# Cross-attention followed by an eight-expert gated feed-forward, both residual

A Trainium2 kernel in Tile, and a series of changes to it. Each change is traced through the code, then its result is given.

The kernel runs attention batch by batch with generators (`attn_group`, `attn_batch`), then an expert feed-forward over two halves of 896 tokens in 128 calls of `step`, each a seven-product Strassen scheme in split float32r. `x1T` holds the normalized tokens of one half; `xs_hi`/`xs_lo` hold its split operands and `cw` the mixing weights that `gather` applies while adding into `acc`. The second half's attention is threaded through the first half's steps: each `offer` advances the first item of `waiting` whose place and kind match. PSUM has eight one-slot tags: `psa` rotates through `tags["list"]`, products use `A`, `B`, `C`, and down projections use `D0` to `D3`. PE, DVE, Activation and Pool run in the order written, and Tile orders accesses between engines by the dependencies of that order.

## The reference

~~~python
import numpy as np
import jax
import jax.numpy as jnp
def _softmax(x, axis=-1):
    return jax.nn.softmax(x, axis=axis)
def _gelu(x):
    return jax.nn.gelu(x, approximate=True)
def _silu(x):
    return jax.nn.silu(x)
def _sigmoid(x):
    return jax.nn.sigmoid(x)
def _layernorm(x, axis=-1, eps=1e-05):
    m = jnp.mean(x, axis=axis, keepdims=True)
    v = jnp.var(x, axis=axis, keepdims=True)
    return (x - m) / jnp.sqrt(v + eps)
def _scatter_add(tgt, idx, src, axis=0):
    return tgt.at[idx].add(src)
def _segment_sum(src, seg, n):
    return jax.ops.segment_sum(src, seg, n)
kernel_name = 'mk_xattn_ffn_d1_seqx_r4_c1189e'
def setup_inputs(seed: int=0):
    np.random.seed(seed)
    _w = jnp.asarray
    def _rec_inputs():
        import jax
        import jax.numpy as jnp
        _rk = jax.random.key(seed)
        x = -0.0003929 + 0.9999 * jax.random.normal(jax.random.fold_in(_rk, 1), (16, 112, 256), jnp.float32)
        _lenS = 112 - jax.random.randint(jax.random.fold_in(_rk, 7), (16,), 0, max(1, 112 // 4) + 1, jnp.int32)
        _lenS2 = 375 - jax.random.randint(jax.random.fold_in(_rk, 8), (16,), 0, max(1, 375 // 4) + 1, jnp.int32)
        _ctx_1024P = jax.random.normal(jax.random.fold_in(_rk, 11), (16, 16, 256), jnp.float32)
        _ctx_1024c = jax.random.dirichlet(jax.random.fold_in(_rk, 511), 0.3 * jnp.ones((16,), jnp.float32), (16, 375))
        _ctx_1024t = jnp.einsum('bsk,bkd->bsd', _ctx_1024c, _ctx_1024P)
        _ctx_1024t = _ctx_1024t * jax.lax.rsqrt(jnp.mean(jnp.square(_ctx_1024t)) + 1e-12) * 0.953939
        ctx_1024 = 2.81802e-05 + 1.00001 * (_ctx_1024t + 0.3 * jax.random.normal(jax.random.fold_in(_rk, 611), (16, 375, 256), jnp.float32))
        return (x, ctx_1024)
    x, ctx_1024 = _rec_inputs()
    def _L0_xattn_setup():
        import jax, jax.numpy as jnp
        import numpy as np
        DIM = 256
        B, TQ, TK = (8, 512, 512)
        key = jax.random.key(seed)
        ks = jax.random.split(key, 8)
        s = 1.0 / np.sqrt(DIM)
        return {'texto': jax.random.normal(ks[0], (B, TQ, DIM), dtype=jnp.float32), 'imagen': jax.random.normal(ks[1], (B, TK, DIM), dtype=jnp.float32), 'Wq': jax.random.normal(ks[2], (DIM, DIM), dtype=jnp.float32) * s, 'bq': jnp.zeros((DIM,), dtype=jnp.float32), 'Wk': jax.random.normal(ks[3], (DIM, DIM), dtype=jnp.float32) * s, 'bk': jnp.zeros((DIM,), dtype=jnp.float32), 'Wv': jax.random.normal(ks[4], (DIM, DIM), dtype=jnp.float32) * s, 'bv': jnp.zeros((DIM,), dtype=jnp.float32)}
    _L0_xattn_all = _L0_xattn_setup()
    _L0_xattn_in = {k: v for k, v in _L0_xattn_all.items() if k in ('Wq', 'bq', 'Wk', 'bk', 'Wv', 'bv')}
    del _L0_xattn_all
    def _L0_ffn_setup():
        import jax, jax.numpy as jnp
        import numpy as np
        B, S, H = (2, 256, 256)
        E, F = (8, 1024)
        GATE_TEMP = 0.1
        key = jax.random.key(seed)
        ks = jax.random.split(key, 6)
        s_h = 1.0 / np.sqrt(H)
        s_f = 1.0 / np.sqrt(F)
        return {'hidden_states': jax.random.normal(ks[0], (B, S, H), dtype=jnp.float32), 'w_router': jax.random.normal(ks[1], (H, E), dtype=jnp.float32) * s_h, 'w_gating': jax.random.normal(ks[2], (H, E), dtype=jnp.float32) * s_h, 'w_gate': jax.random.normal(ks[3], (E, H, F), dtype=jnp.float32) * s_h, 'w_up': jax.random.normal(ks[4], (E, H, F), dtype=jnp.float32) * s_h, 'w_down': jax.random.normal(ks[5], (E, F, H), dtype=jnp.float32) * s_f}
    _L0_ffn_all = _L0_ffn_setup()
    _L0_ffn_in = {k: v for k, v in _L0_ffn_all.items() if k in ('w_router', 'w_gating', 'w_gate', 'w_up', 'w_down')}
    del _L0_ffn_all
    return {'x': x, 'ctx_1024': ctx_1024, 'L0_xattn_Wq': _L0_xattn_in['Wq'], 'L0_xattn_bq': _L0_xattn_in['bq'], 'L0_xattn_Wk': _L0_xattn_in['Wk'], 'L0_xattn_bk': _L0_xattn_in['bk'], 'L0_xattn_Wv': _L0_xattn_in['Wv'], 'L0_xattn_bv': _L0_xattn_in['bv'], 'L0_ffn_w_router': _L0_ffn_in['w_router'], 'L0_ffn_w_gating': _L0_ffn_in['w_gating'], 'L0_ffn_w_gate': _L0_ffn_in['w_gate'], 'L0_ffn_w_up': _L0_ffn_in['w_up'], 'L0_ffn_w_down': _L0_ffn_in['w_down']}
def reference(x, ctx_1024, L0_xattn_Wq, L0_xattn_bq, L0_xattn_Wk, L0_xattn_bk, L0_xattn_Wv, L0_xattn_bv, L0_ffn_w_router, L0_ffn_w_gating, L0_ffn_w_gate, L0_ffn_w_up, L0_ffn_w_down):
    import jax
    import jax.numpy as jnp
    def _L0_xattn_ref(texto, imagen, Wq, bq, Wk, bk, Wv, bv):
        import jax, jax.numpy as jnp
        import numpy as np
        DIM = 256
        B, TQ, TK = (8, 512, 512)
        q = texto @ Wq + bq
        k = imagen @ Wk + bk
        v = imagen @ Wv + bv
        scale = 1.0 / jnp.sqrt(jnp.asarray(texto.shape[-1], dtype=q.dtype))
        scores = jnp.einsum('bqd,bkd->bqk', q, k) * scale
        attn = jax.nn.softmax(scores, axis=-1)
        return jnp.einsum('bqk,bkd->bqd', attn, v)
    def _L0_ffn_ref(hidden_states, w_router, w_gating, w_gate, w_up, w_down):
        import jax, jax.numpy as jnp
        import numpy as np
        B, S, H = (2, 256, 256)
        E, F = (8, 1024)
        GATE_TEMP = 0.1
        x = hidden_states
        router_probs = jax.nn.softmax(jnp.einsum('bsh,he->bse', x, w_router), axis=-1)
        gate_weights = jax.nn.softmax(jnp.einsum('bsh,he->bse', x, w_gating) / GATE_TEMP, axis=-1)
        g = jnp.einsum('bsh,ehf->ebsf', x, w_gate)
        u = jnp.einsum('bsh,ehf->ebsf', x, w_up)
        h = jax.nn.silu(g) * u
        expert_out = jnp.einsum('ebsf,efh->ebsh', h, w_down)
        cw = router_probs * gate_weights
        cw = cw / (jnp.sum(cw, axis=-1, keepdims=True) + 1e-09)
        out = jnp.einsum('ebsh,bse->bsh', expert_out, cw)
        return out
    x = x + _L0_xattn_ref(_layernorm(x, axis=-1), ctx_1024, L0_xattn_Wq, L0_xattn_bq, L0_xattn_Wk, L0_xattn_bk, L0_xattn_Wv, L0_xattn_bv)
    x = x + _L0_ffn_ref(_layernorm(x, axis=-1), L0_ffn_w_router, L0_ffn_w_gating, L0_ffn_w_gate, L0_ffn_w_up, L0_ffn_w_down)
    return x
_drawn_inputs = setup_inputs
def setup_inputs(seed=0):
    import zlib
    import numpy as np
    out = dict(_drawn_inputs(seed))
    spreads = {'L0_xattn_bq': (0.0, 0.312), 'L0_xattn_bk': (0.0, 0.8), 'L0_xattn_bv': (0.0, 0.1)}
    factors = {}
    for name, (base, spread) in spreads.items():
        noise = np.random.default_rng([zlib.crc32(name.encode()), seed]).standard_normal(out[name].shape)
        drawn = base * np.exp(spread * noise) if base else spread * noise
        out[name] = jnp.asarray(drawn.astype(out[name].dtype))
    for name, factor in factors.items():
        out[name] = (out[name] * factor).astype(out[name].dtype)
    return out
~~~

## The kernel

This version passes the check below.

~~~python
from contextlib import ExitStack
import concourse.bass as bass
import concourse.tile as tile
from concourse import mybir
from concourse.masks import make_identity
from concourse._compat import with_exitstack
F32 = mybir.dt.float32
FR = mybir.dt.float32r
AF = mybir.ActivationFunctionType
ALU = mybir.AluOpType
ET = mybir.EngineType
AX = mybir.AxisListType
PSUM = bass.MemoryType.PSUM
X_A11, X_A12, X_A22, X_S1, X_S2, X_S3, X_S4 = range(7)
W_B11, W_B22, W_B21, W_T1, W_T2, W_T3, W_T4 = range(7)
PROD = {
    1: (X_A11, W_B11),
    2: (X_A12, W_B21),
    3: (X_S4, W_B22),
    4: (X_A22, W_T4),
    5: (X_S1, W_T1),
    6: (X_S2, W_T2),
    7: (X_S3, W_T3),
}
@with_exitstack
def kernel_body(
    ctx: ExitStack,
    tc: tile.TileContext,
    x: bass.AP,
    cx: bass.AP,
    Wq: bass.AP,
    bq: bass.AP,
    Wk: bass.AP,
    bk: bass.AP,
    Wv: bass.AP,
    bv: bass.AP,
    w_router: bass.AP,
    w_gating: bass.AP,
    w_gate: bass.AP,
    w_up: bass.AP,
    w_down: bass.AP,
    out: bass.AP,
):
    nc = tc.nc
    P = 128
    B, TQ, D = x.shape
    TK = cx.shape[1]
    E, _, FF = w_gate.shape
    KC = D // P
    NJ = FF // (2 * P)
    NT = B * TQ
    KT = 125
    NK = TK // KT
    G = 4
    GT = G * TQ
    NH = 2
    HT = NT // NH
    HB = B // NH
    N = HT // 2
    NTT = HT // P
    SCALE = 1.0 / 16.0
    EPS = 1e-5
    out_f = out.rearrange("b t d -> (b t) d")
    cpool = ctx.enter_context(tc.tile_pool(name="const", bufs=1))
    fpool = ctx.enter_context(tc.tile_pool(name="ffn", bufs=2))
    apool = ctx.enter_context(tc.tile_pool(name="attn", bufs=2))
    spool = ctx.enter_context(tc.tile_pool(name="small", bufs=3))
    pspool = ctx.enter_context(tc.tile_pool(name="ps", bufs=1, space=PSUM))
    PASSES = ((0, 0), (0, 1), (1, 0))
    def f(t):
        return t.bitcast(F32)
    def psum(tag, name):
        return pspool.tile([P, 512], F32, tag=tag, name=name)
    TAGS_ALL = ["a", "A", "B", "C", "D0", "D1", "D2", "D3"]
    tags = {"list": TAGS_ALL, "n": 0}
    def psa(shape, name):
        t = psum(tags["list"][tags["n"] % len(tags["list"])], name)
        tags["n"] += 1
        n = 1
        for s in shape[1:]:
            n *= s
        v = t[: shape[0], :n]
        if len(shape) == 3:
            v = v.rearrange("p (a b) -> p a b", a=shape[1])
        return v
    zero = fpool.tile([P, 256], F32, tag="y", name="zero", bufs=2)
    nc.vector.memset(zero, 0.0)
    zero = zero.bitcast(mybir.dt.bfloat16)
    ident = cpool.tile([P, P], F32, name="ident")
    make_identity(nc, ident)
    nhalf = cpool.tile([P, G], F32, name="nhalf")
    nc.vector.memset(nhalf, -0.5)
    warm = cpool.tile([P, G], F32, name="warm")
    nc.scalar.activation(warm, nhalf, AF.Exp)
    xs_hi = [cpool.tile([P, N], FR, name=f"xs_hi{i}") for i in range(7)]
    xs_lo = [cpool.tile([P, N], FR, name=f"xs_lo{i}") for i in range(7)]
    x1T = cpool.tile([P, KC, HT], F32, name="x1T")
    acc = [cpool.tile([P, D], F32, name=f"acc{t}") for t in range(NT // P)]
    cw = cpool.tile([P, NT // P, E], F32, name="cw")
    wv_hi = cpool.tile([P, KC, D], FR, name="wv_hi")
    wv_lo = cpool.tile([P, KC, D], FR, name="wv_lo")
    m_sb = cpool.tile([P, KC, D], F32, name="m_sb")
    r_sb = cpool.tile([P, KC], F32, name="r_sb")
    bv_b = cpool.tile([P, D], F32, name="bv_b")
    v_b = cpool.tile([P, D], F32, name="v_b")
    bqk_b = cpool.tile([P, 1], F32, name="bqk_b")
    wr = cpool.tile([P, KC, 2 * E], F32, name="wr")
    xg = {}
    ctxs = {}
    def load_x(g):
        t = apool.tile([TQ, G, D], F32, tag="xg", name=f"xg{g}", bufs=3)
        nc.sync.dma_start(t, x[g * G : (g + 1) * G].rearrange("b t d -> t b d"))
        xg[g] = t
    def load_ctx(b, pool=apool, tag="ctx", bufs=2):
        t = pool.tile([KT, NK, D], F32, tag=tag, name=f"ctx{b}", bufs=bufs)
        nc.sync.dma_start(t, cx[b].rearrange("(c p) d -> p c d", p=KT))
        ctxs[b] = t
    wn = fpool.tile([P, 2, KC, D], F32, tag="hhi", name="wn", bufs=4)
    wT = fpool.tile([P, 2, KC, D], F32, tag="hlo", name="wT", bufs=4)
    bk_c = spool.tile([P, KC], F32, tag="bk_c", name="bk_c", bufs=1)
    b_b = fpool.tile([P, 2, D], F32, tag="dhi", name="b_b", bufs=2)
    bkb = fpool.tile([P, D], F32, tag="y", name="bkb", bufs=2)
    bkb = bkb.rearrange("p (k q) -> p k q", k=KC)
    wv = fpool.tile([P, KC, D], F32, tag="rawd", name="wv", bufs=2)
    def load_weights():
        def row(t, v):
            nc.sync.dma_start(t, v.rearrange("(o d) -> o d", o=1).to_broadcast([P, D]))
        nc.scalar.dma_start(wn[:, 0], Wq.rearrange("(c p) d -> p c d", p=P))
        nc.sync.dma_start(wn[:, 1], Wk.rearrange("(c p) d -> p c d", p=P))
        row(b_b[:, 0], bq)
        with nc.allow_non_contiguous_dma(reason="bias columns"):
            nc.sync.dma_start(bk_c, bk.rearrange("(c p) -> p c", p=P))
        row(b_b[:, 1], bk)
        ctx_early(0)
        ctx_early(1)
        row(bv_b, bv)
        ctx_early(2)
        nc.sync.dma_start(wv, Wv.rearrange("(c p) d -> p c d", p=P))
        ctx_early(3)
        nc.sync.dma_start(wr[:, :, :E], w_router.rearrange("(c p) e -> p c e", p=P))
        nc.sync.dma_start(wr[:, :, E:], w_gating.rearrange("(c p) e -> p c e", p=P))
    def turn_weights():
        for s in range(2):
            for j in range(KC):
                ps = psa([P, D], f"ps_w{s}{j}")
                for i in range(KC):
                    nc.tensor.transpose(
                        ps[:, i * P : (i + 1) * P], wn[:, s, i, j * P : (j + 1) * P], ident
                    )
                nc.scalar.copy(wT[:, s, j, :], ps)
    def join_weights():
        for i in range(KC):
            ps = psa([P, D], f"ps_m{i}")
            for j in range(KC):
                nc.tensor.matmul(
                    ps, wT[:, 0, j, i * P : (i + 1) * P], wT[:, 1, j, :],
                    start=(j == 0), stop=(j == KC - 1),
                )
            nc.scalar.copy(m_sb[:, i, :], ps)
    def join_biases():
        junk = apool.tile([P, D], F32, tag="junk", name="junkb", bufs=1)
        for i in range(KC):
            nc.vector.tensor_tensor_reduce(
                out=junk, in0=wn[:, 1, i, :], in1=b_b[:, 0], scale=1.0, scalar=0.0,
                op0=ALU.mult, op1=ALU.add, accum_out=r_sb[:, i : i + 1],
            )
        nc.vector.tensor_tensor_reduce(
            out=junk, in0=b_b[:, 1], in1=b_b[:, 0], scale=1.0, scalar=0.0,
            op0=ALU.mult, op1=ALU.add, accum_out=bqk_b,
        )
    def join_key_bias():
        ps = psa([P, D], "ps_vb")
        for j in range(KC):
            nc.tensor.matmul(
                ps, bkb[:, j, :], wT[:, 0, j, :], start=(j == 0), stop=(j == KC - 1)
            )
        nc.vector.tensor_copy(v_b, ps)
    qkT = {}
    cs = {}
    def attn_group(g):
        xt = xg[g]
        st = spool.tile([TQ, G, nc.vector.BN_STATS_DIM], F32, tag="st4", name=f"sta{g}", bufs=2)
        mv = spool.tile([TQ, G, nc.vector.BN_AGGR_DIM], F32, tag="mv4", name=f"mva{g}", bufs=2)
        rs = spool.tile([TQ, G], F32, tag="rs4", name=f"rsa{g}", bufs=2)
        for i in range(G):
            if i % 2 == 0:
                yield "rest", 1
            nc.vector.bn_stats(st[:, i, :], xt[:, i, :])
            nc.vector.bn_aggr(mv[:, i, :], st[:, i, :])
        nc.vector.tensor_scalar_add(rs, mv[:, :, 1], EPS)
        nc.gpsimd.tensor_tensor(rs, rs, nhalf[:TQ, :G], op=ALU.pow)
        xn = apool.tile([TQ, G, D], F32, tag="xn", name=f"xn{g}", bufs=1)
        for i in range(G):
            if i % 2 == 0:
                yield "rest", 1
            nc.vector.tensor_scalar(
                xn[:, i, :], xt[:, i, :], mv[:, i, 0:1], rs[:, i : i + 1],
                op0=ALU.subtract, op1=ALU.mult,
            )
            nc.gpsimd.tensor_add(xt[:, i, :], xt[:, i, :], bv_b[:TQ])
        xnT = apool.tile([P, KC, GT], F32, tag="xnT", name=f"xnT{g}", bufs=1)
        c = spool.tile([TQ, G], F32, tag="c", name=f"c{g}", bufs=2)
        junk = apool.tile([TQ, D], F32, tag="junk", name=f"junk{g}", bufs=1)
        for k in range(KC):
            yield "end", None
            ps = psa([P, GT], f"ps_xT{g}_{k}")
            for i in range(G):
                nc.tensor.transpose(
                    ps[:, i * TQ : (i + 1) * TQ], xn[:, i, k * P : (k + 1) * P], ident[:TQ, :TQ]
                )
            nc.scalar.copy(xnT[:, k, :], ps)
        qk = apool.tile([P, KC, GT], F32, tag="qkT", name=f"qkT{g}")
        for m in range(KC):
            yield "end", None
            ps = psa([P, GT], f"ps_qk{g}_{m}")
            for k in range(KC):
                nc.tensor.matmul(
                    ps, m_sb[:, k, m * P : (m + 1) * P], xnT[:, k, :],
                    start=(k == 0), stop=(k == KC - 1),
                )
            nc.scalar.activation(qk[:, m, :], ps, AF.Identity, bias=r_sb[:, m : m + 1])
            for i in range(2 * m, 2 * m + 2):
                nc.vector.tensor_tensor_reduce(
                    out=junk, in0=xn[:, i, :], in1=v_b[:TQ], scale=1.0, scalar=0.0,
                    op0=ALU.mult, op1=ALU.add, accum_out=c[:, i : i + 1],
                )
        nc.vector.tensor_scalar(c, c, bqk_b[:TQ], None, op0=ALU.add)
        cs[g] = c
        qkT[g] = qk
    def attn_batch(b, spread):
        g, i = divmod(b, G)
        ct = ctxs[b]
        if spread:
            t = apool.tile([P, KC, TK], F32, tag="ctT", name=f"ctT{b}", bufs=1)
            ctT = [t[:, k, :] for k in range(KC)]
        else:
            ctT = [tmp("s", f"ctT{b}_{k}", 11)[:, :TK] for k in range(KC)]
        for k in range(KC):
            yield (("end", 1), ("mid", 0))[k]
            ps = psa([P, TK], f"ps_cT{b}_{k}")
            for c in range(NK):
                nc.tensor.transpose(
                    ps[:, c * KT : (c + 1) * KT], ct[:, c, k * P : (k + 1) * P], ident[:KT, :KT]
                )
            if k == 0 or spread:
                nc.scalar.copy(ctT[k], ps)
            else:
                nc.vector.tensor_copy(ctT[k], ps)
        yield "end", 0
        while g not in qkT:
            yield "end", 0
        sc = psa([TQ, TK], f"ps_s{b}")
        for k in range(KC):
            nc.tensor.matmul(
                sc, qkT[g][:, k, i * TQ : (i + 1) * TQ], ctT[k],
                start=(k == 0), stop=(k == KC - 1),
            )
        if spread:
            yield "head", 1
        mx = spool.tile([TQ, 1], F32, tag="mx", name=f"mx{b}")
        nc.vector.reduce_max(mx, sc, axis=AX.X)
        cb = cs[g][:, i : i + 1]
        nc.vector.tensor_scalar(mx, mx, cb, None, op0=ALU.add)
        nb = spool.tile([TQ, 1], F32, tag="nb", name=f"nb{b}")
        nc.vector.tensor_scalar(nb, cb, mx, SCALE, op0=ALU.subtract, op1=ALU.mult)
        yield "act", 1
        p = apool.tile([TQ, TK], F32, tag="p", name=f"p{b}")
        l = spool.tile([TQ, 1], F32, tag="l", name=f"l{b}")
        nc.scalar.activation(p, sc, AF.Exp, bias=nb, scale=SCALE, accum_out=l)
        if spread:
            nc.scalar.activation(warm, nhalf, AF.Silu)
        yield "end", 1
        pT = apool.tile([KT, NK, TQ], F32, tag="pT", name=f"pT{b}")
        ps = psa([KT, NK, TQ], f"ps_pT{b}")
        for c in range(NK):
            nc.tensor.transpose(ps[:, c, :], p[:, c * KT : (c + 1) * KT], ident[:TQ, :TQ])
        if spread:
            yield "act", 0
        nc.scalar.copy(pT, ps)
        rl = spool.tile([TQ, 1], F32, tag="rl", name=f"rl{b}")
        nc.vector.reciprocal(rl, l)
        yield "mid", 0
        aT_hi = apool.tile([P, KC, TQ], FR, tag="aT_hi", name=f"aTh{b}", bufs=2)
        aT_lo = apool.tile([P, KC, TQ], FR, tag="aT_lo", name=f"aTl{b}", bufs=2)
        ps = psa([P, KC, TQ], f"ps_aT{b}")
        for k in range(KC):
            for c in range(NK):
                nc.tensor.matmul(
                    ps[:, k, :], ct[:, c, k * P : (k + 1) * P], pT[:, c, :],
                    start=(c == 0), stop=(c == NK - 1),
                )
        nc.scalar.copy(aT_hi, ps)
        nc.vector.tensor_sub(aT_lo, ps, f(aT_hi))
        yield "end", 1
        po = psa([TQ, D], f"ps_o{b}")
        for k in range(KC):
            for s, (a, w) in enumerate(PASSES):
                nc.tensor.matmul(
                    po, (aT_hi, aT_lo)[a][:, k, :], (wv_hi, wv_lo)[w][:, k, :],
                    start=(k == 0 and s == 0), stop=(k == KC - 1 and s == 2),
                )
        if spread or b >= HB:
            yield "rest", 0
        x1 = apool.tile([TQ, D], F32, tag="x1", name=f"x1_{b}", bufs=2)
        nc.vector.scalar_tensor_tensor(
            x1, po, rl, xg[g][:, i, :], op0=ALU.mult, op1=ALU.add
        )
        t0 = b * TQ
        while t0 < (b + 1) * TQ:
            tt, p0 = divmod(t0, P)
            n = min(P - p0, (b + 1) * TQ - t0)
            nc.sync.dma_start(acc[tt][p0 : p0 + n, :], x1[t0 - b * TQ : t0 - b * TQ + n, :])
            t0 += n
        st = spool.tile([TQ, nc.vector.BN_STATS_DIM], F32, tag="st1", name=f"stb{b}")
        mv = spool.tile([TQ, nc.vector.BN_AGGR_DIM], F32, tag="mv1", name=f"mvb{b}")
        nc.vector.bn_stats(st, x1)
        nc.vector.bn_aggr(mv, st)
        rs = spool.tile([TQ, 1], F32, tag="rs1", name=f"rsb{b}")
        nc.vector.tensor_scalar_add(rs, mv[:, 1:2], EPS)
        nc.gpsimd.tensor_tensor(rs, rs, nhalf[:TQ, :1], op=ALU.pow)
        yield "tail", 0
        x1n = apool.tile([TQ, D], F32, tag="x1n", name=f"x1n{b}", bufs=2)
        nc.vector.tensor_scalar(x1n, x1, mv[:, 0:1], rs, op0=ALU.subtract, op1=ALU.mult)
        yield "mid", 1
        ps = psa([P, KC, TQ], f"ps_x1T{b}")
        for k in range(KC):
            nc.tensor.transpose(ps[:, k, :], x1n[:, k * P : (k + 1) * P], ident[:TQ, :TQ])
        cols = slice((b % HB) * TQ, (b % HB + 1) * TQ)
        nc.scalar.copy(x1T[:, :, cols], ps)
    def blocks_of_x(c0, c1):
        return [x1T[:, k, s * N + c0 : s * N + c1] for s in range(2) for k in range(KC)]
    def split_x(i, src, c0, c1, eng):
        nc.scalar.copy(xs_hi[i][:, c0:c1], src)
        eng.tensor_sub(xs_lo[i][:, c0:c1], src, f(xs_hi[i][:, c0:c1]))
    def logits(ps, *tiles):
        for j in tiles:
            for k in range(KC):
                nc.tensor.matmul(
                    ps[:, j, :], x1T[:, k, j * P : (j + 1) * P], wr[:, k, :],
                    start=(k == 0), stop=(k == KC - 1),
                )
    def route(h):
        if h == 0:
            ps = psum("D3", "ps_lg0")[:, : NTT * 2 * E].rearrange("p (j s) -> p j s", j=NTT)
            logits(ps, *range(0, 3))
            yield "act", 0
            logits(ps, *range(3, 5))
            yield "end", 0
            logits(ps, *range(5, NTT))
        else:
            yield "mid", 1
            ps = psa([P, NTT, 2 * E], "ps_lg1")
            logits(ps, *range(0, 4))
            yield "end", 1
            logits(ps, *range(4, NTT))
        lg = spool.tile([P, NTT, 2, E], F32, tag="lg", name=f"lg{h}", bufs=1)
        nc.scalar.copy(lg, ps.rearrange("p j (s e) -> p j s e", s=2))
        yield "rest", 1
        mx = spool.tile([P, NTT, 2], F32, tag="lmx", name=f"lmx{h}", bufs=1)
        nc.vector.reduce_max(mx, lg, axis=AX.X)
        nc.vector.tensor_sub(lg, lg, mx.unsqueeze(3).to_broadcast([P, NTT, 2, E]))
        yield "act", 1
        nc.scalar.activation(lg[:, :, 0, :], lg[:, :, 0, :], AF.Exp)
        nc.scalar.activation(lg[:, :, 1, :], lg[:, :, 1, :], AF.Exp, scale=10.0)
        nc.scalar.activation(warm, nhalf, AF.Silu)
        yield "rest", 1
        sm = spool.tile([P, NTT, 2], F32, tag="lsm", name=f"lsm{h}", bufs=1)
        nc.vector.reduce_sum(sm, lg, axis=AX.X)
        nc.vector.reciprocal(sm, sm)
        nc.vector.tensor_mul(lg, lg, sm.unsqueeze(3).to_broadcast([P, NTT, 2, E]))
        yield "rest", 1
        pr = spool.tile([P, NTT, E], F32, tag="lpr", name=f"lpr{h}", bufs=1)
        nc.vector.tensor_mul(pr, lg[:, :, 0, :], lg[:, :, 1, :])
        ps_ = spool.tile([P, NTT], F32, tag="lps", name=f"lps{h}", bufs=1)
        nc.vector.reduce_sum(ps_, pr, axis=AX.X)
        nc.vector.tensor_scalar_add(ps_, ps_, 1e-9)
        nc.vector.reciprocal(ps_, ps_)
        nc.vector.tensor_mul(
            cw[:, h * NTT : (h + 1) * NTT, :], pr, ps_.unsqueeze(2).to_broadcast([P, NTT, E])
        )
    steps = [(h, e, j, m) for h in range(NH) for e in range(E) for j in range(NJ) for m in range(2)]
    wts = {}
    wds = {}
    raws = {}
    def load_raw(n):
        if n >= len(steps) or n in raws:
            return
        h, e, j, m = steps[n]
        src = (w_gate, w_up)[m]
        fs = slice(2 * j * P, (2 * j + 2) * P)
        raw = fpool.tile([P, 4, P], F32, tag="raw", name=f"raw{n}", bufs=4)
        nc.sync.dma_start(
            raw.rearrange("p (k s) f -> p k (s f)", k=KC),
            src[e, :, fs].rearrange("(k p) f -> p k f", p=P),
        )
        rd = None
        if m == 1:
            rd = fpool.tile([P, 2, D], F32, tag="rawd", name=f"rawd{n}", bufs=2)
            nc.sync.dma_start(rd, w_down[e, fs, :].rearrange("(s p) d -> p s d", p=P))
        raws[n] = (raw, rd)
    def load_t(n):
        if n >= len(steps):
            return
        load_raw(n)
        raw = raws[n][0]
        b12, b11, b22, b21 = (raw[:, i, :] for i in range(4))
        tt = fpool.tile([P, 4, P], F32, tag="tt", name=f"tt{n}", bufs=2)
        t1, t2, t3, t4 = (tt[:, i, :] for i in range(4))
        nc.gpsimd.tensor_sub(t1, b12, b11)
        nc.gpsimd.tensor_sub(t3, b22, b12)
        nc.gpsimd.tensor_sub(t2, b22, t1)
        nc.gpsimd.tensor_sub(t4, b21, t2)
        hi = fpool.tile([P, 7, P], FR, tag="whi", name=f"whi{n}", bufs=3)
        lo = fpool.tile([P, 7, P], FR, tag="wlo", name=f"wlo{n}", bufs=3)
        wts[n] = (hi, lo)
        tts[n] = tt
    def wparts(n):
        return ((slice(0, 3), raws[n][0][:, 1:4]), (slice(3, 7), tts[n]))
    def load_hi(n, part):
        if n < len(steps):
            d, w = wparts(n)[part]
            nc.scalar.copy(wts[n][0][:, d], w)
    def load_lo(n):
        if n < len(steps) and n not in ready:
            ready.add(n)
            for d, w in wparts(n):
                nc.gpsimd.tensor_sub(wts[n][1][:, d], w, f(wts[n][0][:, d]))
    ready = set()
    tts = {}
    def load_d(n):
        rd = raws[n][1]
        dhi = fpool.tile([P, 2, D], FR, tag="dhi", name=f"dhi{n}", bufs=2)
        dlo = fpool.tile([P, 2, D], FR, tag="dlo", name=f"dlo{n}", bufs=2)
        nc.scalar.copy(dhi, rd)
        nc.gpsimd.tensor_sub(dlo, rd, f(dhi))
        wds[n] = (dhi, dlo)
    downs = []
    banks = {}
    done = {}
    def down_group():
        n, h, e, fi, t, hs, first, last = downs.pop(0)
        if (h, e) not in banks:
            banks[(h, e)] = {}
        bk_ = banks[(h, e)]
        opening = t // 2 not in bk_
        if opening:
            gather(t // 2)
            bk_[t // 2] = psum(f"D{t // 2}", f"pd{h}_{e}_{t // 2}")
        pd = bk_[t // 2][:, (t % 2) * D : (t % 2 + 1) * D]
        for s, (a, w) in enumerate(PASSES):
            nc.tensor.matmul(
                pd, hs[a][:, t * P : (t + 1) * P], wds[n][w][:, fi, :],
                start=(opening and s == 0), stop=(last and s == 2), skip_group_check=True,
            )
        if last:
            done.setdefault(t // 2, []).append((h, e, t, pd))
    def gather(bank, aside=False):
        if len(done.get(bank, ())) < min(2, NTT - 2 * bank):
            return
        for h, e, t, pd in done.pop(bank):
            tt = h * NTT + t
            w = cw[:, tt, e : e + 1]
            if aside:
                y = fpool.tile([P, D], F32, tag="y", name=f"y{h}_{e}_{t}", bufs=2)
                nc.scalar.activation(y, pd, AF.Copy, scale=w)
                nc.gpsimd.tensor_add(acc[tt], acc[tt], y)
            else:
                nc.vector.scalar_tensor_tensor(
                    acc[tt], pd, w, acc[tt], op0=ALU.mult, op1=ALU.add
                )
            if e == E - 1:
                nc.sync.dma_start(out_f[tt * P : (tt + 1) * P, :], acc[tt])
    def prod(n, ps, i, start, stop):
        xi, wi = PROD[i]
        for s, (w, a) in enumerate(PASSES):
            nc.tensor.matmul(
                ps, wts[n][w][:, wi, :], (xs_hi, xs_lo)[a][xi],
                start=(start and s == 0), stop=(stop and s == 2), skip_group_check=True,
            )
    KEEP = 6
    def unwritten(d):
        n, _, _, fi, t = d[:5]
        halves = ((0,), (0, 1), (1,))[(t > 2) + (t > 3)]
        return n == newest[0] and any(f"hlo{T}{1 - fi}" in carry for T in halves)
    newest = [None]
    owed = [0]
    def fill(k, old_only=False):
        owed[0] += k
        while owed[0] and len(downs) > KEEP and not unwritten(downs[0]) and not (
            old_only and downs[0][0] == newest[0]
        ):
            down_group()
            owed[0] -= 1
        if len(downs) <= KEEP:
            owed[0] = 0
    sg = {}
    def tmp(tag, n, bufs=1):
        return fpool.tile([P, N], F32, tag=tag, name=f"{tag}_{n}", bufs=bufs)
    def silu(n, blk, src):
        s = tmp("s", f"{n}s", 11) if blk == (0, 0) else src
        nc.scalar.activation(s, src, AF.Silu)
        sg[blk] = s
    carry = {}
    def finish(*names):
        for name in names:
            if name in carry:
                carry.pop(name)()
    def parts(hid, blk):
        T, F = blk
        return [t[:, T * N : (T + 1) * N] for t in hid[F]]
    def keep_hidden(hid, blk):
        hi, lo = parts(hid, blk)
        s = sg[blk]
        nc.scalar.copy(hi, s)
        carry["hlo%d%d" % blk] = lambda: nc.vector.tensor_sub(lo, s, f(hi))
    def put_off(hid, blk, src):
        s = sg[blk]
        hi, lo = parts(hid, blk)
        carry["hf%d%d" % blk] = lambda: nc.vector.tensor_mul(s, s, src)
        carry["hhi%d%d" % blk] = lambda: nc.scalar.copy(hi, s)
        carry["hlo%d%d" % blk] = lambda: nc.vector.tensor_sub(lo, s, f(hi))
    waiting = []
    def offer(place, kind):
        for it in waiting:
            if it[1][0] == place and it[1][1] in (kind, None):
                it[1] = next(it[0], None)
                if it[1] is None:
                    waiting.remove(it)
                return
    def background(gen):
        waiting.append([gen, next(gen)])
    def step(n, new_x=None):
        h, e, j, m = steps[n]
        up = m == 1
        load_raw(n + 3)
        load_t(n + 2)
        load_lo(n + 1)
        if up:
            hid = [
                (
                    fpool.tile([P, HT], FR, tag="hhi", name=f"hhi{n}_{F}", bufs=4),
                    fpool.tile([P, HT], FR, tag="hlo", name=f"hlo{n}_{F}", bufs=4),
                )
                for F in range(2)
            ]
        def renew(*blocks):
            if new_x:
                for k in blocks:
                    new_x(k)
        pa, pb, pc = (psum(t, f"p{t}{n}")[:, :N] for t in "ABC")
        finish("hf10", "hf01", "lo_S3")
        if up:
            finish("hlo11")
            gather(1)
        offer("head", m)
        prod(n, pa, 1, True, False)
        v1 = tmp("v1", n, 2)
        nc.scalar.copy(v1, pa)
        finish("silu01", "hhi10", "hhi01")
        offer("act", m)
        renew("A11")
        prod(n, pb, 6, True, False)
        w16 = tmp("s", f"{n}w", 11)
        nc.vector.tensor_add(w16, v1, pb)
        if up:
            finish("hlo10")
            newest[0] = n
            finish("lo_A11")
        else:
            finish("hlo00", "hlo01")
            gather(2, True)
        load_hi(n + 2, 0)
        renew("S2")
        prod(n, pc, 5, True, False)
        fill(1, not up)
        prod(n, pa, 2, False, True)
        if up:
            nc.vector.tensor_mul(sg[(0, 0)], sg[(0, 0)], pa)
            load_hi(n + 2, 1)
            load_d(n)
            renew("S1")
        else:
            silu(n, (0, 0), pa)
            gather(3, True)
            load_hi(n + 2, 1)
        prod(n, pb, 7, False, False)
        u3 = tmp("s", f"{n}u", 11)
        nc.vector.tensor_add(u3, v1, pb)
        c22 = u3
        nc.vector.tensor_add(c22, u3, pc)
        crowded = any(it[1] == ("rest", 0) for it in waiting)
        offer("rest", m)
        fill(2)
        offer("mid", m)
        fill(1)
        if up:
            keep_hidden(hid, (0, 0))
            renew("A12")
        else:
            gather(0, crowded)
            silu(n, (1, 1), c22)
        prod(n, pb, 4, False, True)
        c21 = tmp("s", f"{n}c", 11)
        nc.vector.tensor_add(c21, v1, pb)
        if up:
            nc.vector.tensor_mul(sg[(1, 1)], sg[(1, 1)], c22)
            keep_hidden(hid, (1, 1))
            finish("lo_S1")
            offer("tail", m)
            renew("S3", "A22")
        else:
            silu(n, (1, 0), c21)
            offer("tail", m)
        fill(2)
        prod(n, pc, 3, False, True)
        c12 = w16
        nc.vector.tensor_add(c12, w16, pc)
        fill(1)
        offer("end", m)
        renew("S4")
        if up:
            for blk, src in (((1, 0), c21), ((0, 1), c12)):
                put_off(hid, blk, src)
        else:
            carry["silu01"] = lambda: silu(n, (0, 1), c12)
        if up:
            T_OF = (range(0, 3), range(4, NTT), range(3, 4))
            order = [(0, t) for t in T_OF[0]]
            order += [(1, t) for t in T_OF[1]]
            order += [(0, t) for t in T_OF[1]] + [(0, 3)]
            order += [(1, t) for t in T_OF[0]] + [(1, 3)]
            seen = set()
            for F, t in order:
                last = j == NJ - 1 and t in seen
                seen.add(t)
                downs.append((n, h, e, 1 - F, t, hid[F], j == 0, last))
    ctx.enter_context(tc.manual_schedule(engines={ET.PE, ET.DVE, ET.Activation, ET.Pool}))
    V, GP = nc.vector, nc.gpsimd
    WARM = 8
    idle = psum("a", "idle")
    def go(gen, n=1):
        for _ in range(n):
            next(gen, None)
    def ctx_early(b):
        load_ctx(b, fpool, ("hhi", "hlo")[b % 2], 4)
    FIRST = HB + 2
    start = [max(0, 2 * b - 2) for b in range(FIRST)]
    load_x(0)
    load_weights()
    load_x(1)
    ctx_early(4)
    load_x(2)
    groups = {0: attn_group(0)}
    batches = {}
    at = [0] * FIRST
    def batch(b, n=1):
        if at[b] == 0:
            batches[b] = attn_batch(b, False)
            next(batches[b])
        go(batches[b], n)
        at[b] += n
    def tick(t, order=(3, 4, 2, 5, 6, 0, 1, 8, 7)):
        for s in order:
            for b in range(FIRST):
                if t - start[b] == s == at[b] and not (b >= HB and s == 8):
                    batch(b)
        for b in range(5, FIRST):
            if t == start[b] - 4:
                ctx_early(b)
    for _ in range(WARM):
        nc.tensor.matmul(idle, zero[:, :P], zero, start=True, stop=True)
    go(groups[0], 3)
    nc.vector.tensor_copy(bkb, bk_c.unsqueeze(2).to_broadcast([P, KC, P]))
    join_biases()
    turn_weights()
    join_weights()
    go(groups[0], 2)
    batch(0, 2)
    go(groups[0], 2)
    join_key_bias()
    nc.scalar.copy(wv_hi, wv)
    nc.gpsimd.tensor_sub(wv_lo, wv, f(wv_hi))
    batch(1, 2)
    go(groups[0], 2)
    groups[1] = attn_group(1)
    go(groups[1], 3)
    batch(2, 2)
    batch(0)
    batch(1)
    batch(3, 2)
    batch(2)
    a_sum = []
    for tag in ("whi", "wlo"):
        t = fpool.tile([P, 2, N], F32, tag=tag, name=f"sx{tag}", bufs=3)
        a_sum += [t[:, 0, :], t[:, 1, :]]
    def sums(b, eng):
        c0 = (b - HB // 2) * TQ
        c1 = c0 + TQ
        a11, a12, a21, a22 = blocks_of_x(c0, c1)
        s1, s2, s3, s4 = (t[:, c0:c1] for t in a_sum)
        nc.vector.tensor_add(s1, a21, a22)
        nc.vector.tensor_sub(s2, s1, a11)
        split_x(X_S2, s2, c0, c1, eng)
        nc.vector.tensor_sub(s3, a11, a21)
        split_x(X_S1, s1, c0, c1, eng)
        nc.vector.tensor_sub(s4, a12, s2)
        split_x(X_S3, s3, c0, c1, eng)
        split_x(X_A22, a22, c0, c1, eng)
        split_x(X_S4, s4, c0, c1, eng)
    last = start[HB - 1] + 8
    tags["list"] = [t for t in TAGS_ALL if t != "D3"]
    for t in range(3, last - 1):
        tick(t, (6, 4, 2, 0, 8) if t == last - 2 else (3, 4, 2, 5, 6, 0, 1, 8, 7))
        go(groups[1], {3: 2, 5: 1, 6: 1, 7: 2}.get(t, 0))
        if t == 8:
            groups[2] = attn_group(2)
        if 8 <= t <= 15:
            go(groups[2], 2 if t == 8 else 1)
        if t in (6, 8):
            load_t(t // 2 - 3)
        if t in (9, 11):
            load_hi(t // 2 - 4, 0)
            load_hi(t // 2 - 4, 1)
        if t == 10:
            load_lo(0)
        if t == 11:
            load_x(3)
        if t in (12, 14):
            i = t // 2 - 6
            split_x((X_A11, X_A12)[i], blocks_of_x(0, N)[i], 0, N, GP)
        if t in (last - 5, last - 3):
            sums(HB - 4 + (t - last + 5) // 2, GP)
    tick(last - 1, (3, 5, 4, 6))
    sums(HB - 2, GP)
    tick(last - 1, (7,))
    router = route(0)
    first = next(router)
    tick(last, (8,))
    sums(HB - 1, V)
    tick(last)
    tags["list"] = ["D2"]
    def second_half():
        yield "mid", 0
        yield from batches[HB + 1]
        for b in range(FIRST, B):
            if b + 1 < B:
                load_ctx(b + 1)
            yield from attn_batch(b, True)
        yield from route(1)
        yield from sums_later()
    def sums_later():
        a11, a12, a21, a22 = blocks_of_x(0, N)
        for i in range(2):
            t = apool.tile([P, KC, GT], F32, tag="qkT", name=f"sx{i}b")
            a_sum[2 * i], a_sum[2 * i + 1] = t[:, 0, :], t[:, 1, :]
        s1, s2, s3, s4 = a_sum
        for o, u, v, op in (
            (s1, a21, a22, ALU.add), (s2, s1, a11, ALU.subtract),
            (s3, a11, a21, ALU.subtract), (s4, a12, s2, ALU.subtract),
        ):
            if o is not s2 and o is not s4:
                yield "rest", 1
            nc.gpsimd.tensor_tensor(o, u, v, op=op)
    def new_x(name):
        a11, a12, a21, a22 = blocks_of_x(0, N)
        s1, s2, s3, s4 = a_sum
        i, src = {
            "A11": (X_A11, a11), "A12": (X_A12, a12), "A22": (X_A22, a22), "S1": (X_S1, s1),
            "S2": (X_S2, s2), "S3": (X_S3, s3), "S4": (X_S4, s4),
        }[name]
        nc.scalar.copy(xs_hi[i], src)
        if name in ("A11", "S1", "S3"):
            carry["lo_" + name] = lambda: V.tensor_sub(xs_lo[i], src, f(xs_hi[i]))
        else:
            GP.tensor_sub(xs_lo[i], src, f(xs_hi[i]))
    load_ctx(FIRST)
    per_half = len(steps) // NH
    for n in range(len(steps)):
        if n == 0:
            waiting += [[router, first], [batches[HB], ("rest", 0)]]
            background(second_half())
            background(attn_group(3))
        if n == 1:
            tags["list"] = ["a"]
        assert not (waiting and n == per_half - 1)
        step(n, new_x if n == per_half - 1 else None)
    KEEP = 0
    finish("hf10", "hf01", "hlo11", "hhi10", "hhi01", "hlo00", "hlo10", "hlo01")
    while downs:
        down_group()
        for bank in range(4):
            gather(bank)
_INS = [
    "x", "ctx_1024", "L0_xattn_Wq", "L0_xattn_bq", "L0_xattn_Wk", "L0_xattn_bk", "L0_xattn_Wv",
    "L0_xattn_bv", "L0_ffn_w_router", "L0_ffn_w_gating", "L0_ffn_w_gate", "L0_ffn_w_up",
    "L0_ffn_w_down",
]
_OUTS = [((16, 112, 256), "float32")]
def kernel(**inputs):
    import numpy as _np
    import concourse.bacc as _bacc
    import concourse.tile as _tile
    from concourse import mybir as _mybir
    from concourse.bass_utils import run_bass_kernel_spmd as _run
    nc = _bacc.Bacc("TRN2", target_bir_lowering=False, num_devices=1)
    arrays, args = {}, []
    for name in _INS:
        a = _np.ascontiguousarray(inputs[name])
        arrays[f"in_{name}_dram"] = a
        args.append(
            nc.dram_tensor(
                f"in_{name}_dram", a.shape, _mybir.dt.from_np(a.dtype), kind="ExternalInput"
            ).ap()
        )
    for i, (shape, dtype) in enumerate(_OUTS):
        dt = _mybir.dt.from_np(_np.dtype(dtype))
        args.append(nc.dram_tensor(f"out_{i}_dram", shape, dt, kind="ExternalOutput").ap())
    with _tile.TileContext(nc) as tc:
        kernel_body(tc, *args)
    r = _run(nc, [arrays], core_ids=[0])
    got = tuple(r.results[0][f"out_{i}_dram"] for i in range(len(_OUTS)))
    return got[0]
~~~

## The check

Each version is built for the chip and then run in the instruction-level simulator with its race detector on. The run must end, and the outputs must be finite and agree with the reference within bounds. A version can fail by a data race (a PSUM bank conflict among them), a semaphore race, a deadlock, NaN or inf, wrong values, a read of memory that it has not written, or a refusal by the build. The simulator fills memory that was never written with NaN and refuses most reads of bytes that still belong to an earlier tile. Tile gives a tile its slot at its first write; tiles of one tag take their slots in the order in which the code first writes them, while other ready work may be reordered; a deadlock over slots is found when the kernel is built.

## Change 1, to the kernel above

~~~diff
--- before.py
+++ after.py
@@ -66,7 +66,6 @@
     apool = ctx.enter_context(tc.tile_pool(name="attn", bufs=2))
     spool = ctx.enter_context(tc.tile_pool(name="small", bufs=3))
     pspool = ctx.enter_context(tc.tile_pool(name="ps", bufs=1, space=PSUM))
-    PASSES = ((0, 0), (0, 1), (1, 0))
     def f(t):
         return t.bitcast(F32)
     def psum(tag, name):
@@ -83,9 +82,8 @@
         if len(shape) == 3:
             v = v.rearrange("p (a b) -> p a b", a=shape[1])
         return v
-    zero = fpool.tile([P, 256], F32, tag="y", name="zero", bufs=2)
+    zero = cpool.tile([P, 512], mybir.dt.bfloat16, name="zero")
     nc.vector.memset(zero, 0.0)
-    zero = zero.bitcast(mybir.dt.bfloat16)
     ident = cpool.tile([P, P], F32, name="ident")
     make_identity(nc, ident)
     nhalf = cpool.tile([P, G], F32, name="nhalf")
@@ -97,8 +95,7 @@
     x1T = cpool.tile([P, KC, HT], F32, name="x1T")
     acc = [cpool.tile([P, D], F32, name=f"acc{t}") for t in range(NT // P)]
     cw = cpool.tile([P, NT // P, E], F32, name="cw")
-    wv_hi = cpool.tile([P, KC, D], FR, name="wv_hi")
-    wv_lo = cpool.tile([P, KC, D], FR, name="wv_lo")
+    wv_sb = cpool.tile([P, KC, D], F32, name="wv_sb")
     m_sb = cpool.tile([P, KC, D], F32, name="m_sb")
     r_sb = cpool.tile([P, KC], F32, name="r_sb")
     bv_b = cpool.tile([P, D], F32, name="bv_b")
@@ -119,9 +116,7 @@
     wT = fpool.tile([P, 2, KC, D], F32, tag="hlo", name="wT", bufs=4)
     bk_c = spool.tile([P, KC], F32, tag="bk_c", name="bk_c", bufs=1)
     b_b = fpool.tile([P, 2, D], F32, tag="dhi", name="b_b", bufs=2)
-    bkb = fpool.tile([P, D], F32, tag="y", name="bkb", bufs=2)
-    bkb = bkb.rearrange("p (k q) -> p k q", k=KC)
-    wv = fpool.tile([P, KC, D], F32, tag="rawd", name="wv", bufs=2)
+    bkb = cpool.tile([P, KC, P], F32, name="bkb")
     def load_weights():
         def row(t, v):
             nc.sync.dma_start(t, v.rearrange("(o d) -> o d", o=1).to_broadcast([P, D]))
@@ -135,7 +130,7 @@
         ctx_early(1)
         row(bv_b, bv)
         ctx_early(2)
-        nc.sync.dma_start(wv, Wv.rearrange("(c p) d -> p c d", p=P))
+        nc.sync.dma_start(wv_sb, Wv.rearrange("(c p) d -> p c d", p=P))
         ctx_early(3)
         nc.sync.dma_start(wr[:, :, :E], w_router.rearrange("(c p) e -> p c e", p=P))
         nc.sync.dma_start(wr[:, :, E:], w_gating.rearrange("(c p) e -> p c e", p=P))
@@ -280,8 +275,7 @@
         rl = spool.tile([TQ, 1], F32, tag="rl", name=f"rl{b}")
         nc.vector.reciprocal(rl, l)
         yield "mid", 0
-        aT_hi = apool.tile([P, KC, TQ], FR, tag="aT_hi", name=f"aTh{b}", bufs=2)
-        aT_lo = apool.tile([P, KC, TQ], FR, tag="aT_lo", name=f"aTl{b}", bufs=2)
+        aT = apool.tile([P, KC, TQ], F32, tag="aT", name=f"aT{b}", bufs=2)
         ps = psa([P, KC, TQ], f"ps_aT{b}")
         for k in range(KC):
             for c in range(NK):
@@ -289,17 +283,12 @@
                     ps[:, k, :], ct[:, c, k * P : (k + 1) * P], pT[:, c, :],
                     start=(c == 0), stop=(c == NK - 1),
                 )
-        nc.scalar.copy(aT_hi, ps)
-        nc.vector.tensor_sub(aT_lo, ps, f(aT_hi))
+        nc.scalar.copy(aT, ps)
         yield "end", 1
         po = psa([TQ, D], f"ps_o{b}")
         for k in range(KC):
-            for s, (a, w) in enumerate(PASSES):
-                nc.tensor.matmul(
-                    po, (aT_hi, aT_lo)[a][:, k, :], (wv_hi, wv_lo)[w][:, k, :],
-                    start=(k == 0 and s == 0), stop=(k == KC - 1 and s == 2),
-                )
-        if spread or b >= HB:
+            nc.tensor.matmul(po, aT[:, k, :], wv_sb[:, k, :], start=(k == 0), stop=(k == KC - 1))
+        if spread:
             yield "rest", 0
         x1 = apool.tile([TQ, D], F32, tag="x1", name=f"x1_{b}", bufs=2)
         nc.vector.scalar_tensor_tensor(
@@ -332,30 +321,20 @@
     def split_x(i, src, c0, c1, eng):
         nc.scalar.copy(xs_hi[i][:, c0:c1], src)
         eng.tensor_sub(xs_lo[i][:, c0:c1], src, f(xs_hi[i][:, c0:c1]))
-    def logits(ps, *tiles):
-        for j in tiles:
-            for k in range(KC):
-                nc.tensor.matmul(
-                    ps[:, j, :], x1T[:, k, j * P : (j + 1) * P], wr[:, k, :],
-                    start=(k == 0), stop=(k == KC - 1),
-                )
+    def logits(h, ps, j):
+        for k in range(KC):
+            nc.tensor.matmul(
+                ps[:, j, :], x1T[:, k, j * P : (j + 1) * P], wr[:, k, :],
+                start=(k == 0), stop=(k == KC - 1),
+            )
     def route(h):
-        if h == 0:
-            ps = psum("D3", "ps_lg0")[:, : NTT * 2 * E].rearrange("p (j s) -> p j s", j=NTT)
-            logits(ps, *range(0, 3))
-            yield "act", 0
-            logits(ps, *range(3, 5))
-            yield "end", 0
-            logits(ps, *range(5, NTT))
-        else:
-            yield "mid", 1
-            ps = psa([P, NTT, 2 * E], "ps_lg1")
-            logits(ps, *range(0, 4))
-            yield "end", 1
-            logits(ps, *range(4, NTT))
+        yield "mid", 1
+        ps = psa([P, NTT, 2 * E], f"ps_lg{h}")
+        for j in range(NTT):
+            logits(h, ps, j)
+        yield "tail", 1
         lg = spool.tile([P, NTT, 2, E], F32, tag="lg", name=f"lg{h}", bufs=1)
-        nc.scalar.copy(lg, ps.rearrange("p j (s e) -> p j s e", s=2))
-        yield "rest", 1
+        nc.vector.tensor_copy(lg, ps.rearrange("p j (s e) -> p j s e", s=2))
         mx = spool.tile([P, NTT, 2], F32, tag="lmx", name=f"lmx{h}", bufs=1)
         nc.vector.reduce_max(mx, lg, axis=AX.X)
         nc.vector.tensor_sub(lg, lg, mx.unsqueeze(3).to_broadcast([P, NTT, 2, E]))
@@ -434,6 +413,7 @@
         nc.scalar.copy(dhi, rd)
         nc.gpsimd.tensor_sub(dlo, rd, f(dhi))
         wds[n] = (dhi, dlo)
+    PASSES = ((0, 0), (0, 1), (1, 0))
     downs = []
     banks = {}
     done = {}
@@ -678,8 +658,6 @@
     batch(0, 2)
     go(groups[0], 2)
     join_key_bias()
-    nc.scalar.copy(wv_hi, wv)
-    nc.gpsimd.tensor_sub(wv_lo, wv, f(wv_hi))
     batch(1, 2)
     go(groups[0], 2)
     groups[1] = attn_group(1)
~~~

The change makes the value projection one float32 product with `wv_sb`, gives `zero` and `bkb` their own buffers, drops the `b >= HB` yield and restructures `route`. Two things are to be checked: whether `route(0)` reads all of `x1T` before `batches[HB]` or `batches[HB + 1]` overwrites it, and whether `batches[HB]`, queued as `("rest", 0)`, resumes with its remaining work intact.

`start[8]` is 14, `start[9]` is 16 and `last` is 20, so the ticks leave `batches[8]` after seven advances and `batches[9]` after five, at `("mid", 0)`. `first = next(router)` stops at `("mid", 1)` with no logits made. `waiting` then holds router, `batches[8]`, `second_half`, `attn_group(3)`, and `offer` advances only the first match.

In step 1 both router and `batches[8]` stand at `("mid", 1)`; router is first, so its seven logits tiles read all 896 columns of `x1T`, and `ps_lg0` is copied out of tag `a` at step 1 `tail`, before batch 9's `po` asks for that tag. Batch 8 writes columns 0:112 in step 3 and batch 9 writes 112:224 in step 5, both later in program order.

Without the `b >= HB` yield, batch 8's last tick runs `po`, `x1`, the `acc` DMAs and `rs`, and stops at `"tail", 0`. The label `("rest", 0)` decides only where it is next resumed: step 0 computes `x1n`, step 3 transposes it. Nothing is skipped or repeated. `po` is consumed within its own resume, so no PSUM tile is carried into step 0.

Verdict: it passes the check.

Result: the version passed the check.

## Change 2, on top of change 1

~~~diff
--- before.py
+++ after.py
@@ -82,8 +82,6 @@
         if len(shape) == 3:
             v = v.rearrange("p (a b) -> p a b", a=shape[1])
         return v
-    zero = cpool.tile([P, 512], mybir.dt.bfloat16, name="zero")
-    nc.vector.memset(zero, 0.0)
     ident = cpool.tile([P, P], F32, name="ident")
     make_identity(nc, ident)
     nhalf = cpool.tile([P, G], F32, name="nhalf")
@@ -118,22 +116,18 @@
     b_b = fpool.tile([P, 2, D], F32, tag="dhi", name="b_b", bufs=2)
     bkb = cpool.tile([P, KC, P], F32, name="bkb")
     def load_weights():
-        def row(t, v):
-            nc.sync.dma_start(t, v.rearrange("(o d) -> o d", o=1).to_broadcast([P, D]))
         nc.scalar.dma_start(wn[:, 0], Wq.rearrange("(c p) d -> p c d", p=P))
         nc.sync.dma_start(wn[:, 1], Wk.rearrange("(c p) d -> p c d", p=P))
-        row(b_b[:, 0], bq)
         with nc.allow_non_contiguous_dma(reason="bias columns"):
-            nc.sync.dma_start(bk_c, bk.rearrange("(c p) -> p c", p=P))
-        row(b_b[:, 1], bk)
-        ctx_early(0)
-        ctx_early(1)
-        row(bv_b, bv)
-        ctx_early(2)
-        nc.sync.dma_start(wv_sb, Wv.rearrange("(c p) d -> p c d", p=P))
-        ctx_early(3)
-        nc.sync.dma_start(wr[:, :, :E], w_router.rearrange("(c p) e -> p c e", p=P))
-        nc.sync.dma_start(wr[:, :, E:], w_gating.rearrange("(c p) e -> p c e", p=P))
+            nc.scalar.dma_start(bk_c, bk.rearrange("(c p) -> p c", p=P))
+        for i, b in enumerate((bq, bk)):
+            nc.scalar.dma_start(
+                b_b[:, i], b.rearrange("(o d) -> o d", o=1).to_broadcast([P, D])
+            )
+        nc.scalar.dma_start(bv_b, bv.rearrange("(o d) -> o d", o=1).to_broadcast([P, D]))
+        nc.scalar.dma_start(wv_sb, Wv.rearrange("(c p) d -> p c d", p=P))
+        nc.scalar.dma_start(wr[:, :, :E], w_router.rearrange("(c p) e -> p c e", p=P))
+        nc.scalar.dma_start(wr[:, :, E:], w_gating.rearrange("(c p) e -> p c e", p=P))
     def turn_weights():
         for s in range(2):
             for j in range(KC):
@@ -163,7 +157,6 @@
             out=junk, in0=b_b[:, 1], in1=b_b[:, 0], scale=1.0, scalar=0.0,
             op0=ALU.mult, op1=ALU.add, accum_out=bqk_b,
         )
-    def join_key_bias():
         ps = psa([P, D], "ps_vb")
         for j in range(KC):
             nc.tensor.matmul(
@@ -332,9 +325,9 @@
         ps = psa([P, NTT, 2 * E], f"ps_lg{h}")
         for j in range(NTT):
             logits(h, ps, j)
-        yield "tail", 1
         lg = spool.tile([P, NTT, 2, E], F32, tag="lg", name=f"lg{h}", bufs=1)
-        nc.vector.tensor_copy(lg, ps.rearrange("p j (s e) -> p j s e", s=2))
+        nc.scalar.copy(lg, ps.rearrange("p j (s e) -> p j s e", s=2))
+        yield "rest", 1
         mx = spool.tile([P, NTT, 2], F32, tag="lmx", name=f"lmx{h}", bufs=1)
         nc.vector.reduce_max(mx, lg, axis=AX.X)
         nc.vector.tensor_sub(lg, lg, mx.unsqueeze(3).to_broadcast([P, NTT, 2, E]))
@@ -616,8 +609,6 @@
                 downs.append((n, h, e, 1 - F, t, hid[F], j == 0, last))
     ctx.enter_context(tc.manual_schedule(engines={ET.PE, ET.DVE, ET.Activation, ET.Pool}))
     V, GP = nc.vector, nc.gpsimd
-    WARM = 8
-    idle = psum("a", "idle")
     def go(gen, n=1):
         for _ in range(n):
             next(gen, None)
@@ -627,8 +618,9 @@
     start = [max(0, 2 * b - 2) for b in range(FIRST)]
     load_x(0)
     load_weights()
+    for b in range(5):
+        ctx_early(b)
     load_x(1)
-    ctx_early(4)
     load_x(2)
     groups = {0: attn_group(0)}
     batches = {}
@@ -647,26 +639,20 @@
         for b in range(5, FIRST):
             if t == start[b] - 4:
                 ctx_early(b)
-    for _ in range(WARM):
-        nc.tensor.matmul(idle, zero[:, :P], zero, start=True, stop=True)
     go(groups[0], 3)
     nc.vector.tensor_copy(bkb, bk_c.unsqueeze(2).to_broadcast([P, KC, P]))
-    join_biases()
     turn_weights()
-    join_weights()
     go(groups[0], 2)
     batch(0, 2)
     go(groups[0], 2)
-    join_key_bias()
+    join_weights()
     batch(1, 2)
+    join_biases()
+    batch(2, 2)
     go(groups[0], 2)
-    groups[1] = attn_group(1)
-    go(groups[1], 3)
-    batch(2, 2)
     batch(0)
     batch(1)
     batch(3, 2)
-    batch(2)
     a_sum = []
     for tag in ("whi", "wlo"):
         t = fpool.tile([P, 2, N], F32, tag=tag, name=f"sx{tag}", bufs=3)
@@ -685,11 +671,10 @@
         split_x(X_S3, s3, c0, c1, eng)
         split_x(X_A22, a22, c0, c1, eng)
         split_x(X_S4, s4, c0, c1, eng)
-    last = start[HB - 1] + 8
-    tags["list"] = [t for t in TAGS_ALL if t != "D3"]
+    groups[1], groups[2], last = attn_group(1), None, start[HB - 1] + 8
     for t in range(3, last - 1):
         tick(t, (6, 4, 2, 0, 8) if t == last - 2 else (3, 4, 2, 5, 6, 0, 1, 8, 7))
-        go(groups[1], {3: 2, 5: 1, 6: 1, 7: 2}.get(t, 0))
+        go(groups[1], {3: 3, 4: 2, 5: 1, 6: 1, 7: 2}.get(t, 0))
         if t == 8:
             groups[2] = attn_group(2)
         if 8 <= t <= 15:
@@ -711,15 +696,14 @@
     tick(last - 1, (3, 5, 4, 6))
     sums(HB - 2, GP)
     tick(last - 1, (7,))
-    router = route(0)
-    first = next(router)
     tick(last, (8,))
     sums(HB - 1, V)
     tick(last)
-    tags["list"] = ["D2"]
+    tags["list"] = ["a"]
     def second_half():
-        yield "mid", 0
-        yield from batches[HB + 1]
+        for b, place in ((HB + 1, ("mid", 0)), (HB, ("rest", 1))):
+            yield place
+            yield from batches[b]
         for b in range(FIRST, B):
             if b + 1 < B:
                 load_ctx(b + 1)
@@ -755,11 +739,9 @@
     per_half = len(steps) // NH
     for n in range(len(steps)):
         if n == 0:
-            waiting += [[router, first], [batches[HB], ("rest", 0)]]
+            background(route(0))
             background(second_half())
             background(attn_group(3))
-        if n == 1:
-            tags["list"] = ["a"]
         assert not (waiting and n == per_half - 1)
         step(n, new_x if n == per_half - 1 else None)
     KEEP = 0
~~~

The change drops the warm-up matmuls, moves loads to the scalar queue, reorders the weight and bias joins, and queues `route(0)` and `batches[HB]` differently. Two things are to be checked: whether `m_sb`, `r_sb` and `v_b` are written before `attn_group(0)` reads them, and whether `route(0)` reads `x1T` before the resumed `batches[HB + 1]` and `batches[HB]` overwrite it.

`go(groups[0], 3)` stops group 0 before its normalization, and the next two `go(groups[0], 2)` calls make `xn` and then both halves of `xnT`. `join_weights()` now writes `m_sb`; `join_biases()` writes `r_sb`, `bqk_b` and, in its added tail, `v_b`. In group 0, only the following `go(groups[0], 2)` runs the loop over `m` that reads them, and it ends by setting `qkT[0]`, before `batch(0)` forms scores. All three tiles are therefore written ahead of their readers. `bkb` and `wT`, which `v_b` needs, are filled earlier still.

At step 0 `waiting` holds `route(0)` at `("mid", 1)`, `second_half` at `("mid", 0)` and `attn_group(3)`. Batch 9 advances at step 0 `mid`, step 1 `end` and step 2 `tail`, and writes `x1T` columns 112:224 at step 3 `mid`. `route(0)` takes step 1 `mid`, so its logits read all 896 columns first. Batch 8 follows through `second_half` in step 9. `cw` is finished at step 7 `rest`, while the first `last` down groups are appended at the end of step 7.

Verdict: it passes the check.

Result: the version passed the check.

## Change 3, on top of change 2

~~~diff
--- before.py
+++ after.py
@@ -281,7 +281,7 @@
         po = psa([TQ, D], f"ps_o{b}")
         for k in range(KC):
             nc.tensor.matmul(po, aT[:, k, :], wv_sb[:, k, :], start=(k == 0), stop=(k == KC - 1))
-        if spread:
+        if spread or b >= HB:
             yield "rest", 0
         x1 = apool.tile([TQ, D], F32, tag="x1", name=f"x1_{b}", bufs=2)
         nc.vector.scalar_tensor_tensor(
@@ -325,9 +325,9 @@
         ps = psa([P, NTT, 2 * E], f"ps_lg{h}")
         for j in range(NTT):
             logits(h, ps, j)
+        yield "tail", 1
         lg = spool.tile([P, NTT, 2, E], F32, tag="lg", name=f"lg{h}", bufs=1)
-        nc.scalar.copy(lg, ps.rearrange("p j (s e) -> p j s e", s=2))
-        yield "rest", 1
+        nc.vector.tensor_copy(lg, ps.rearrange("p j (s e) -> p j s e", s=2))
         mx = spool.tile([P, NTT, 2], F32, tag="lmx", name=f"lmx{h}", bufs=1)
         nc.vector.reduce_max(mx, lg, axis=AX.X)
         nc.vector.tensor_sub(lg, lg, mx.unsqueeze(3).to_broadcast([P, NTT, 2, E]))
@@ -548,7 +548,6 @@
         fill(1, not up)
         prod(n, pa, 2, False, True)
         if up:
-            nc.vector.tensor_mul(sg[(0, 0)], sg[(0, 0)], pa)
             load_hi(n + 2, 1)
             load_d(n)
             renew("S1")
@@ -561,6 +560,8 @@
         nc.vector.tensor_add(u3, v1, pb)
         c22 = u3
         nc.vector.tensor_add(c22, u3, pc)
+        if up:
+            nc.vector.tensor_mul(sg[(0, 0)], sg[(0, 0)], pa)
         crowded = any(it[1] == ("rest", 0) for it in waiting)
         offer("rest", m)
         fill(2)
@@ -672,6 +673,7 @@
         split_x(X_A22, a22, c0, c1, eng)
         split_x(X_S4, s4, c0, c1, eng)
     groups[1], groups[2], last = attn_group(1), None, start[HB - 1] + 8
+    tags["list"] = [t for t in TAGS_ALL if t != "D3"]
     for t in range(3, last - 1):
         tick(t, (6, 4, 2, 0, 8) if t == last - 2 else (3, 4, 2, 5, 6, 0, 1, 8, 7))
         go(groups[1], {3: 3, 4: 2, 5: 1, 6: 1, 7: 2}.get(t, 0))
@@ -696,14 +698,15 @@
     tick(last - 1, (3, 5, 4, 6))
     sums(HB - 2, GP)
     tick(last - 1, (7,))
+    router = route(0)
+    first = next(router)
     tick(last, (8,))
     sums(HB - 1, V)
     tick(last)
-    tags["list"] = ["a"]
+    tags["list"] = ["D2"]
     def second_half():
-        for b, place in ((HB + 1, ("mid", 0)), (HB, ("rest", 1))):
-            yield place
-            yield from batches[b]
+        yield "mid", 0
+        yield from batches[HB + 1]
         for b in range(FIRST, B):
             if b + 1 < B:
                 load_ctx(b + 1)
@@ -739,9 +742,11 @@
     per_half = len(steps) // NH
     for n in range(len(steps)):
         if n == 0:
-            background(route(0))
+            waiting += [[router, first], [batches[HB], ("rest", 0)]]
             background(second_half())
             background(attn_group(3))
+        if n == 1:
+            tags["list"] = ["a"]
         assert not (waiting and n == per_half - 1)
         step(n, new_x if n == per_half - 1 else None)
     KEEP = 0
~~~

The change restores the `b >= HB` yield, starts `route(0)` early, limits the `psa` tags in stages, and delays the multiply of `sg[(0, 0)]` by `pa`. Two things are to be checked: whether the `po` held by `batches[HB]` occupies a PSUM tag that step 0 can leave alone until `"rest"`, and whether `route(0)` reads `x1T` before `batches[HB]` overwrites it.

`psa` picks `tags["list"][tags["n"] % len(tags["list"])]`. Before the loop 21 calls are made: 4 in `turn_weights`, 4 in group 0, 3 in the joins, 10 in batches 0 to 3. Before batch 8's `po` come 63 more: 8 for groups 1 and 2, 18 for batches 0 to 3, 28 for batches 4 to 7, 5 for batch 8, 4 for batch 9. Index 84 over seven tags gives 0, tag `a`.

Step 0 uses `A`, `B`, `C`, and `["D2"]` serves batch 9's `aT`; `downs` is empty. `offer("rest", 0)` issues `x1`, the last reader of `po`, before the list becomes `["a"]` at step 1. So `po` blocks nothing.

Router is first in `waiting` and takes step 1 `mid`, reading all of `x1T`; batch 8 gets `mid` in step 3 and batch 9 in step 5. `ps_lg0` is copied out of tag `a` at step 1 `tail`. Batch 9's own `po` holds `a` from step 1 `end` to step 2 `rest`, with no `psa` call between. The moved multiply still follows product 2 into `pa` and precedes `keep_hidden`.

Verdict: it passes the check.

Result: the version passed the check.

## Change 4, on top of change 2

~~~diff
--- before.py
+++ after.py
@@ -325,16 +325,15 @@
         ps = psa([P, NTT, 2 * E], f"ps_lg{h}")
         for j in range(NTT):
             logits(h, ps, j)
+        yield "tail", 1
         lg = spool.tile([P, NTT, 2, E], F32, tag="lg", name=f"lg{h}", bufs=1)
-        nc.scalar.copy(lg, ps.rearrange("p j (s e) -> p j s e", s=2))
-        yield "rest", 1
+        nc.vector.tensor_copy(lg, ps.rearrange("p j (s e) -> p j s e", s=2))
         mx = spool.tile([P, NTT, 2], F32, tag="lmx", name=f"lmx{h}", bufs=1)
         nc.vector.reduce_max(mx, lg, axis=AX.X)
         nc.vector.tensor_sub(lg, lg, mx.unsqueeze(3).to_broadcast([P, NTT, 2, E]))
-        yield "act", 1
+        yield "act", 0
         nc.scalar.activation(lg[:, :, 0, :], lg[:, :, 0, :], AF.Exp)
         nc.scalar.activation(lg[:, :, 1, :], lg[:, :, 1, :], AF.Exp, scale=10.0)
-        nc.scalar.activation(warm, nhalf, AF.Silu)
         yield "rest", 1
         sm = spool.tile([P, NTT, 2], F32, tag="lsm", name=f"lsm{h}", bufs=1)
         nc.vector.reduce_sum(sm, lg, axis=AX.X)
@@ -493,10 +492,11 @@
         carry["hhi%d%d" % blk] = lambda: nc.scalar.copy(hi, s)
         carry["hlo%d%d" % blk] = lambda: nc.vector.tensor_sub(lo, s, f(hi))
     waiting = []
+    newstep=[0]
     def offer(place, kind):
         for it in waiting:
             if it[1][0] == place and it[1][1] in (kind, None):
-                it[1] = next(it[0], None)
+                print('OFF',newstep[0],place,kind,it[0].gi_frame.f_locals.get('b') , it[0].__name__);it[1] = next(it[0], None)
                 if it[1] is None:
                     waiting.remove(it)
                 return
@@ -505,6 +505,7 @@
     def step(n, new_x=None):
         h, e, j, m = steps[n]
         up = m == 1
+        newstep[0] = n
         load_raw(n + 3)
         load_t(n + 2)
         load_lo(n + 1)
@@ -738,10 +739,14 @@
     load_ctx(FIRST)
     per_half = len(steps) // NH
     for n in range(len(steps)):
+        if n == 4:
+            waiting.insert(0, None)
+            background(route(0))
+            waiting[0] = waiting.pop()
         if n == 0:
-            background(route(0))
             background(second_half())
             background(attn_group(3))
+        if waiting and n == per_half - 1: print('LEFT', [(w[0].__name__, w[1]) for w in waiting])
         assert not (waiting and n == per_half - 1)
         step(n, new_x if n == per_half - 1 else None)
     KEEP = 0
~~~

The change edits the yields and copy in `route`, adds prints, and queues `route(0)` first in `waiting` at step 4 instead of step 0. Two things are to be checked: whether `x1T` still holds every first-half column when `route(0)` computes its logits, and whether `route(0)` finishes `cw` before the first `gather` reads it.

`second_half` and `attn_group(3)` enter `waiting` at step 0, and `route(0)` only at step 4. Batch 9 therefore advances unhindered: `aT` at step 0 `mid`, `po` and `x1` at step 1 `end`, `x1n` at step 2 `tail`. At step 3 `mid` nothing stands ahead of it, so it copies into `x1T` with `b % HB` = 1, columns 112:224. `route(0)` starts at `("mid", 1)`; step 4 has kind 0, so it makes its logits in step 5. Tiles `j` = 0 and 1 then read batch 9's tokens where batch 1's stood. Columns 0:112 are still batch 0's, since batch 8 writes them in step 7.

`cw` itself is in time: step 5 `tail`, step 6 `act`, step 7 `rest`, step 9 `rest`. The first `last` group is taken by a `fill` later in step 9, and `gather(2, True)` of step 10 first finds two.

Dependencies follow program order, so no race arises. The 112 rows of batch 1 mix their experts by batch 9's weights, and those outputs are wrong.

Verdict: it gives wrong values.

Result: the version gave wrong values.

~~~text
output 0 (16, 112, 256): relative error 1.465e-01 (under 2e-2 is asked for); farthest at (1, 82, 71): -2.3370749950408936 for 1.2984936237335205
~~~
